# A change to a kernel

A Trainium2 kernel in Tile for eight cores. Each change is traced through the code before it is run; then its result is given, and at the end why.

## The inputs

From the reference program:

~~~python
kernel_name = 'mk_seq_preln_d1_jaxref_r8_1265df'
~~~

The reference program's inputs, by name, type and shape, before any split over the cores:

~~~text
L0_attn_normalized_resid_pre: bfloat16 [16, 512, 128]
L0_attn_Qs: bfloat16 [16, 128, 64]
L0_attn_Qbs: bfloat16 [16, 64]
L0_attn_Ks: bfloat16 [16, 128, 64]
L0_attn_Kbs: bfloat16 [16, 64]
L0_attn_Vs: bfloat16 [16, 128, 64]
L0_attn_Vbs: bfloat16 [16, 64]
L0_attn_O: bfloat16 [16, 64, 128]
L0_attn_Ob: bfloat16 [128]
L0_ffn_w_gate: bfloat16 [352, 128]
L0_ffn_w_up: bfloat16 [352, 128]
L0_ffn_w_down: bfloat16 [128, 352]
~~~

## The kernel

This version passes the check below. Lines that stand in the diff are not repeated here, as marked.

~~~python
# ... lines 1 to 6 stand in the diff
ACTF = mybir.ActivationFunctionType
X = mybir.AxisListType.X
BF = mybir.dt.bfloat16
F32 = mybir.dt.float32
F16 = mybir.dt.float16
FR = mybir.dt.float32r
I32 = mybir.dt.int32
H, D, K = 16, 128, 64
NB, S = 2, 512
I = 352
TWO22 = float(2 ** 22)
def input_shard_spec():
    return {"L0_attn_normalized_resid_pre": (("core_a", "core_b", "hbm"), None, None)}
def kernel(tc, ins, outs):
    nc = tc.nc
    x = ins["L0_attn_normalized_resid_pre"]
    Wq, Wk, Wv, O = (ins["L0_attn_" + n] for n in ("Qs", "Ks", "Vs", "O"))
# ... lines 24 to 296 stand in the diff
~~~

## The check

Each version is built for the chip and then run in the instruction-level simulator with its race detector on. The run must end, and the outputs must be finite and agree with the reference within bounds. A version can fail by a data race, a semaphore race, a deadlock, NaN or inf, wrong values, a read of memory that it has not written, or a refusal by the build. The simulator fills memory that was never written with NaN and refuses most reads of bytes that still belong to an earlier tile. Tile gives a tile its slot at its first write; tiles of one tag take their slots in the order in which the code first writes them, while other ready work may be reordered; a deadlock over slots is found when the kernel is built. The race detector takes semaphore waits and drains, with what follows from them, as order. Queue order serves between TensorE's matmuls and transposes, except in the row-tile case below; on another engine it does not order a compute instruction's write after an earlier compute instruction's read, whatever the distance. It also counts as data races, when nothing orders them, two engines on one PSUM bank and 32-partition quadrant, reads included; two matmuls from different row tiles of one tiling mode into one bank and quadrant; and two Pool instructions in which different Q7 cores both read or both write the same 16 partitions, the cores being counted from each operand's start partition. A wait on an engine's compute instruction covers its earlier compute instructions. Most reads of SBUF or PSUM bytes last written under another tensor's name are refused, padding included.

## Change 1, to the kernel above

~~~diff
--- before.py
+++ after.py
@@ -1,6 +1,5 @@
-import numpy as np
+import contextlib
 import concourse.bass as bass
-import concourse.tile as tile
 from concourse import mybir
 from concourse.masks import make_identity
 ALU = mybir.AluOpType
@@ -24,273 +23,359 @@
     bq, bk, bv, ob = (ins["L0_attn_" + n] for n in ("Qbs", "Kbs", "Vbs", "Ob"))
     wg, wu, wd = (ins["L0_ffn_" + n] for n in ("w_gate", "w_up", "w_down"))
     out = outs[0]
-    import contextlib
     with contextlib.ExitStack() as es:
         cst = es.enter_context(tc.tile_pool(name="cst", bufs=1))
+        wk1 = es.enter_context(tc.tile_pool(name="wk1", bufs=1))
         wk2 = es.enter_context(tc.tile_pool(name="wk2", bufs=2))
-        wk1 = es.enter_context(tc.tile_pool(name="wk1", bufs=1))
         psS = es.enter_context(tc.tile_pool(name="psS", bufs=2, space=bass.MemoryType.PSUM))
-        psZ = es.enter_context(tc.tile_pool(name="psZ", bufs=1, space=bass.MemoryType.PSUM))
+        psZ = es.enter_context(tc.tile_pool(name="psZ", bufs=2, space=bass.MemoryType.PSUM))
         psM = es.enter_context(tc.tile_pool(name="psM", bufs=2, space=bass.MemoryType.PSUM))
         x_sb = cst.tile([128, NB, 4, D], BF, name="x_sb")
-        for b in range(NB):
-            nc.sync.dma_start(out=x_sb[:, b], in_=x[b].rearrange("(t p) d -> p t d", p=128))
-        wq_sb = cst.tile([128, H, K], BF, name="wq_sb")
-        wk_sb = cst.tile([128, H, K], BF, name="wk_sb")
-        wv_sb = cst.tile([128, H, K], BF, name="wv_sb")
-        bqk_sb = cst.tile([16, D], BF, name="bqk_sb")
-        nc.scalar.dma_start(out=bqk_sb[0:8, :], in_=bq[:, :].rearrange("(a h) k -> a (h k)", h=2))
-        nc.scalar.dma_start(out=bqk_sb[8:16, :], in_=bk[:, :].rearrange("(a h) k -> a (h k)", h=2))
-        bv_sb = cst.tile([8, D], BF, name="bv_sb")
-        nc.scalar.dma_start(out=bv_sb[:], in_=bv[:, :].rearrange("(a h) k -> a (h k)", h=2))
-        for g in range(4):
-            nc.scalar.dma_start(out=wq_sb[:, 4 * g:4 * g + 4], in_=Wq[4 * g:4 * g + 4].rearrange("h d k -> d h k"))
-            nc.sync.dma_start(out=wk_sb[:, 4 * g:4 * g + 4], in_=Wk[4 * g:4 * g + 4].rearrange("h d k -> d h k"))
+        wq_sb = wk1.tile([128, H, K], BF, name="wq_sb")
+        wk_sb = wk1.tile([128, H, K], BF, name="wk_sb", tag="wk_sb")
+        wv_sb = wk1.tile([128, H, K], BF, name="wv_sb", tag="wv_sb")
+        o_sb = cst.tile([128, 8, D], BF, name="o_sb")
+        nc.sync.dma_start(out=x_sb[:, 0], in_=x[0].rearrange("(t p) d -> p t d", p=128))
+        bqk_sb = cst.tile([24, D], BF, name="bqk_sb")
         for g in range(2):
-            nc.sync.dma_start(out=wv_sb[:, 8 * g:8 * g + 8], in_=Wv[8 * g:8 * g + 8].rearrange("h d k -> d h k"))
-        o_sb = cst.tile([128, 8, D], BF, name="o_sb")
+            hs = slice(8 * g, 8 * g + 8)
+            nc.scalar.dma_start(out=wq_sb[:, hs], in_=Wq[hs].rearrange("h d k -> d h k"))
+            nc.sync.dma_start(out=wk_sb[:, hs], in_=Wk[hs].rearrange("h d k -> d h k"))
+        for j, t in enumerate((bq, bk, bv)):
+            nc.scalar.dma_start(out=bqk_sb[8 * j:8 * j + 8, :], in_=t[:, :].rearrange("(a h) k -> a (h k)", h=2))
+        for g in range(2):
+            hs = slice(8 * g, 8 * g + 8)
+            nc.sync.dma_start(out=wv_sb[:, hs], in_=Wv[hs].rearrange("h d k -> d h k"))
+        nc.sync.dma_start(out=x_sb[:, 1], in_=x[1].rearrange("(t p) d -> p t d", p=128))
         nc.scalar.dma_start(out=o_sb[:], in_=O[:, :, :].rearrange("(a h) k d -> (h k) a d", h=2))
         ob_sb = cst.tile([128, D], BF, name="ob_sb")
-        nc.gpsimd.dma_start(out=ob_sb[:], in_=ob[:].unsqueeze(0).to_broadcast([128, D]))
+        nc.sync.dma_start(out=ob_sb[:], in_=ob[:].unsqueeze(0).to_broadcast([128, D]))
         wf = cst.tile([128, 1120], BF, name="wf")
-        nc.gpsimd.memset(wf[:, 0:768], 0.0)
+        nc.vector.memset(wf[:, 0:768], 0.0)
         for j, w in ((0, wg), (1, wu)):
-            nc.gpsimd.dma_start(out=wf[:, 384 * j:384 * j + 256].rearrange("p (t d) -> p t d", t=2),
-                                in_=w[0:256, :].rearrange("(t p) d -> p t d", p=128))
-            nc.gpsimd.dma_start(out=wf[0:96, 384 * j + 256:384 * j + 384], in_=w[256:352, :])
-        nc.gpsimd.dma_start(out=wf[:, 768:1120], in_=wd[:, :])
-        wqr = cst.tile([128, H, K], FR, name="wqr")
-        wkr = cst.tile([128, H, K], FR, name="wkr")
-        wvr = cst.tile([128, H, K], FR, name="wvr")
-        orr = cst.tile([128, 8, D], FR, name="orr")
-        for g in range(4):
-            for dst, src in ((wqr, wq_sb), (wkr, wk_sb)):
-                nc.vector.tensor_copy(dst[:, 4 * g:4 * g + 4], src[:, 4 * g:4 * g + 4])
-            if g % 2:
-                nc.scalar.copy(wvr[:, 4 * g - 4:4 * g + 4], wv_sb[:, 4 * g - 4:4 * g + 4])
-        nc.gpsimd.tensor_copy(orr[:], o_sb[:])
+            nc.sync.dma_start(out=wf[:, 384 * j:384 * j + 256].rearrange("p (t d) -> p t d", t=2),
+                              in_=w[0:256, :].rearrange("(t p) d -> p t d", p=128))
+            nc.scalar.dma_start(out=wf[0:96, 384 * j + 256:384 * j + 384], in_=w[256:352, :])
+        nc.sync.dma_start(out=wf[:, 768:1120], in_=wd[:, :])
         ident = cst.tile([128, 128], BF, name="ident")
         make_identity(nc, ident[:])
         identr = cst.tile([128, 128], FR, name="identr")
         nc.vector.tensor_copy(identr[:], ident[:])
         identh = cst.tile([128, 128], F16, name="identh")
-        nc.vector.tensor_copy(identh[:], ident[:])
-        maskT = cst.tile([128, 128], BF, name="maskT")
+        nc.gpsimd.tensor_copy(identh[:], ident[:])
+        mhalf = cst.tile([128, 8], F32, name="mhalf")
+        nc.gpsimd.memset(mhalf[:], -0.5)
+        maskT = cst.tile([128, 4, 128], BF, name="maskT")
         nc.gpsimd.memset(maskT[:], 0.0)
-        nc.gpsimd.affine_select(out=maskT[:], in_=maskT[:], compare_op=ALU.is_ge, fill=-30000.0, base=0,
-                                pattern=[[1, 128]], channel_multiplier=-1)
+        nc.gpsimd.affine_select(out=maskT[:], in_=maskT[:], compare_op=ALU.is_ge, fill=-1e30, base=0,
+                                pattern=[[0, 4], [1, 128]], channel_multiplier=-1)
         vaug = cst.tile([128, NB * 4, H, 66], FR, name="vaug")
         ones = cst.tile([128, 256], BF, name="ones")
-        nc.gpsimd.memset(ones[:], 1.0)
-        nc.gpsimd.tensor_copy(vaug[:, :, :, K:66].rearrange("p t h k -> p (t h) k"), ones[:].rearrange("p (a k) -> p a k", k=2))
-        pt = psM.tile([128, 512], F32, name="pt", tag="m")
-        psb = psM.tile([128, 64], BF, name="psb", tag="m")
-        nc.tensor.transpose(psb[:, 0:16], bqk_sb[:], ident[0:16, 0:16])
-        nc.tensor.transpose(psb[:, 16:24], bv_sb[:], ident[0:8, 0:8])
-        bqkT = cst.tile([128, 16], F32, name="bqkT")
-        nc.vector.tensor_copy(bqkT[:], psb[:, 0:16])
-        bvT = cst.tile([128, 8, 128], BF, name="bvT")
-        nc.vector.tensor_copy(bvT[:], psb[:, 16:24].unsqueeze(2).to_broadcast([128, 8, 128]))
-        for j in range(8):
-            nc.tensor.matmul(pt[:, 0:128], lhsT=bvT[:, j], rhs=o_sb[:, j], start=(j == 0), stop=(j == 7))
-        cvec = cst.tile([128, D], F32, name="cvec")
-        nc.vector.tensor_tensor(cvec[:], pt[:, 0:128], ob_sb[:], op=ALU.add)
-        mhalf = cst.tile([128, 8], F32, name="mhalf")
-        nc.gpsimd.memset(mhalf[:], -0.5)
-        def quant(eng, src, ncol, dst, pool, tag, tie=1.0):
-            nb = ncol // 16
-            s3 = src.rearrange("p (n j) -> p n j", j=16)
-            am = pool.tile([128, nb], F32, name="am" + tag, tag="am" + tag)
-            nc.vector.tensor_reduce(am[:], s3, axis=X, op=ALU.max, apply_absolute_value=True)
-            sc = pool.tile([128, nb], F32, name="sc" + tag, tag="sc" + tag)
-            nc.vector.tensor_scalar(sc[:], am[:], 1.0 / 6.0, 1e-12, op0=ALU.mult, op1=ALU.max)
-            iv = pool.tile([128, nb], F32, name="iv" + tag, tag="iv" + tag)
-            nc.vector.reciprocal(iv[:], sc[:])
-            nc.vector.tensor_scalar(iv[:], iv[:], TWO22 * tie, None, op0=ALU.mult)
-            Y = pool.tile([128, ncol], F32, name="Y" + tag, tag="Y" + tag)
-            Y3 = Y[:].rearrange("p (n j) -> p n j", j=16)
-            eng.tensor_tensor(Y3, s3, iv[:].unsqueeze(2).to_broadcast([128, nb, 16]), op=ALU.mult)
-            y = pool.tile([128, ncol], F32, name="y" + tag, tag="y" + tag)
-            eng.tensor_scalar(y[:], Y[:], 2.0 ** -22, None, op0=ALU.mult)
-            t = y
-            A = Y
-            nc.vector.tensor_scalar(A[:].bitcast(I32), Y[:].bitcast(I32), 0x7FFFFFFF, None, op0=ALU.bitwise_and)
-            nc.vector.scalar_tensor_tensor(t[:], A[:], TWO22 + 2.0, y[:], op0=ALU.max, op1=ALU.add)
-            r = pool.tile([128, ncol], BF, name="r" + tag, tag="r" + tag)
-            nc.vector.scalar_tensor_tensor(r[:], A[:], TWO22 + 2.0, t[:], op0=ALU.max, op1=ALU.subtract)
-            ns = pool.tile([128, nb], F32, name="ns" + tag, tag="ns" + tag)
-            nc.vector.tensor_scalar(ns[:], sc[:], -1.0, None, op0=ALU.mult)
-            eng.tensor_tensor(dst.rearrange("p (n j) -> p n j", j=16), r[:].rearrange("p (n j) -> p n j", j=16),
-                              ns[:].unsqueeze(2).to_broadcast([128, nb, 16]), op=ALU.mult)
-        def layernorm(src, n, dst, tag):
-            st = wk2.tile([128, n, 6], F32, name="st" + tag, tag="st")
-            mv = wk2.tile([128, n, 2], F32, name="mv" + tag, tag="mv")
-            for i in range(n):
-                nc.vector.bn_stats(st[:, i], src[:, i])
+        nc.vector.memset(ones[:], 1.0)
+        nc.gpsimd.tensor_copy(vaug[:, :, :, K:66].rearrange("p t h k -> p (t h) k"),
+                              ones[:].rearrange("p (a k) -> p a k", k=2))
+        def ln_stats(srcs, tag):
+            n = len(srcs)
+            st = wk2.tile([128, n, 6], F32, name="st" + tag, tag="st" + tag)
+            mv = wk2.tile([128, n, 2], F32, name="mv" + tag, tag="mv" + tag)
+            for i, s in enumerate(srcs):
+                nc.vector.bn_stats(st[:, i], s)
             for i in range(n):
                 nc.vector.bn_aggr(mv[:, i], st[:, i])
-            rs = wk2.tile([128, n], F32, name="rs" + tag, tag="rs")
-            nc.gpsimd.tensor_scalar(rs[:], mv[:, :, 1], 1e-5, None, op0=ALU.add)
-            nc.gpsimd.tensor_tensor(rs[:], rs[:], mhalf[:, 0:n], op=ALU.pow)
-            for i in range(n):
-                nc.vector.tensor_scalar(dst[:, i], src[:, i], mv[:, i, 0:1], rs[:, i:i + 1],
+            ve = wk2.tile([128, n], F32, name="ve" + tag, tag="ve" + tag)
+            nc.vector.tensor_scalar(ve[:], mv[:, :, 1], 1e-5, None, op0=ALU.add)
+            rs = wk2.tile([128, n], F32, name="rs" + tag, tag="rs" + tag)
+            nc.gpsimd.tensor_tensor(rs[:], ve[:], mhalf[:, 0:n], op=ALU.pow)
+            return mv, rs
+        xnT = cst.tile([128, NB, S], FR, name="xnT")
+        def ln1(b):
+            mv, rs = ln_stats([x_sb[:, b, t] for t in range(4)], "a")
+            xn = wk1.tile([128, 4, D], FR, name="xn", tag="xn")
+            for t in range(4):
+                nc.vector.tensor_scalar(xn[:, t], x_sb[:, b, t], mv[:, t, 0:1], rs[:, t:t + 1],
                                         op0=ALU.subtract, op1=ALU.mult)
-        xnT = cst.tile([128, NB, S], FR, name="xnT")
-        for b in range(NB):
-            xn = wk2.tile([128, 4, D], FR, name="xn", tag="xn")
-            layernorm(x_sb[:, b], 4, xn, "a")
             pT = psM.tile([128, 4, 128], FR, name="pT", tag="m")
             for t in range(4):
                 nc.tensor.transpose(pT[:, t], xn[:, t], identr[:])
-            nc.vector.tensor_copy(xnT[:, b].rearrange("p (t q) -> p t q", t=4), pT[:])
-        xr = cst.tile([128, NB, 4, D], F32, name="xr")
-        nc.gpsimd.tensor_tensor(xr[:].rearrange("p b t d -> p (b t) d"), x_sb[:].rearrange("p b t d -> p (b t) d"),
-                                cvec[:].unsqueeze(1).to_broadcast([128, NB * 4, D]), op=ALU.add)
-        wgT = cst.tile([128, 384], F16, name="wgT")
-        wuT = cst.tile([128, 384], F16, name="wuT")
-        wdT = cst.tile([128, 3, 128], BF, name="wdT")
-        def prep_ffn_weights():
-            wfq = cst.tile([128, 1120], F16, name="wfq")
-            quant(nc.gpsimd, wf[:], 1120, wfq[:], wk1, "h", tie=1.0 - 2.0 ** -19)
-            for j, dst in ((0, wgT), (1, wuT)):
-                pw = psM.tile([128, 3, 128], F16, name="pw", tag="m")
-                for t in range(3):
-                    nc.tensor.transpose(pw[:, t], wfq[:, 384 * j + 128 * t:384 * j + 128 * t + 128], identh[:])
-                nc.vector.tensor_copy(dst[:].rearrange("p (t q) -> p t q", t=3), pw[:])
-            pw = psM.tile([128, 3, 128], F16, name="pw", tag="m")
-            for t in range(3):
-                n = 128 if t < 2 else 96
-                nc.tensor.transpose(pw[0:n, t], wfq[:, 768 + 128 * t:768 + 128 * t + n], identh[:])
-            nc.vector.tensor_copy(wdT[:, 0:2], pw[:, 0:2])
-            nc.vector.tensor_copy(wdT[0:96, 2], pw[0:96, 2])
-        zTs = {}
-        def vproj(b):
-            for t in range(4):
-                for c in range(2):
-                    pv = psM.tile([128, 512], F32, name="pv", tag="m")
-                    nc.tensor.matmul(pv[:], lhsT=xnT[:, b, t * 128:(t + 1) * 128],
-                                     rhs=wvr[:, 8 * c:8 * c + 8].rearrange("p h k -> p (h k)"), start=True, stop=True)
-                    nc.vector.tensor_copy(vaug[:, b * 4 + t, 8 * c:8 * c + 8, 0:K], pv[:].rearrange("p (h k) -> p h k", k=K))
-        rl_all = cst.tile([128, NB, 8, 2, 4], F32, name="rl_all")
+            nc.scalar.copy(xnT[:, b].rearrange("p (t q) -> p t q", t=4), pT[:])
+        wqr = cst.tile([128, H, K], FR, name="wqr")
+        wkr = cst.tile([128, H, K], FR, name="wkr")
+        wvr = cst.tile([128, H, K], FR, name="wvr")
+        orr = cst.tile([128, 8, D], FR, name="orr")
+        qTs = cst.tile([128, NB, 8, S], FR, name="qTs")
+        kTs = cst.tile([128, NB, 8, S], FR, name="kTs")
+        bqkT = cst.tile([128, 24], F32, name="bqkT")
         def qkproj(b, hp):
-            qT = wk2.tile([128, S], FR, name="qT", tag="qT")
-            kT = wk2.tile([128, S], FR, name="kT", tag="kT")
-            for dst, w, o in ((qT, wqr, 0), (kT, wkr, 8)):
+            for dst, w, o in ((qTs, wqr, 0), (kTs, wkr, 8)):
                 pp = psM.tile([128, 512], F32, name="pp", tag="m")
                 nc.tensor.matmul(pp[:], lhsT=w[:, 2 * hp:2 * hp + 2].rearrange("p h k -> p (h k)"), rhs=xnT[:, b],
                                  start=True, stop=True)
-                nc.vector.tensor_scalar(dst[:], pp[:], bqkT[:, o + hp:o + hp + 1], None, op0=ALU.add)
-            return qT, kT
-        def scores(b, hp, qT, kT):
-            P = []
-            for c in range(3):
-                ps = psS.tile([128, 2, 512], F32, name="ps", tag="s")
-                w = 512 if c < 2 else 256
-                segs = {0: [(0, 0, 512)], 1: [(1, 0, 384), (3, 384, 128)], 2: [(2, 0, 256)]}[c]
-                for kb, off, n in segs:
-                    for hh in range(2):
-                        pr = slice(64 * hh, 64 * hh + 64)
-                        nc.tensor.matmul(ps[:, hh, off:off + n], lhsT=kT[pr, kb * 128:kb * 128 + 128],
-                                         rhs=qT[pr, kb * 128:512], start=(off == 0), stop=False,
-                                         skip_group_check=True)
-                for kb, off, n in segs:
-                    for hh in range(2):
-                        nc.tensor.matmul(ps[:, hh, off:off + 128], lhsT=ident[:], rhs=maskT[:], start=False, stop=True,
-                                         skip_group_check=True)
-                pp = wk2.tile([128, 2, w], FR, name="P%d" % c, tag="P%d" % c)
-                nc.scalar.activation(pp[:], ps[:, :, 0:w], ACTF.Exp, scale=0.125)
-                P.append(pp)
+                if o == 0:
+                    nc.vector.tensor_scalar(dst[:, b, hp], pp[:], bqkT[:, o + hp:o + hp + 1], None, op0=ALU.add)
+                else:
+                    nc.scalar.activation(dst[:, b, hp], pp[:], ACTF.Identity, bias=bqkT[:, o + hp:o + hp + 1])
+        def vproj(b, t):
+            for c in range(2):
+                pv = psM.tile([128, 512], F32, name="pv", tag="m")
+                nc.tensor.matmul(pv[:], lhsT=xnT[:, b, t * 128:(t + 1) * 128],
+                                 rhs=wvr[:, 8 * c:8 * c + 8].rearrange("p h k -> p (h k)"), start=True, stop=True)
+                dst = vaug[:, b * 4 + t, 8 * c:8 * c + 8, 0:K]
+                if c == 0:
+                    nc.vector.tensor_copy(dst, pv[:].rearrange("p (h k) -> p h k", k=K))
+                else:
+                    nc.scalar.copy(dst, pv[:].rearrange("p (h k) -> p h k", k=K))
+        def pairs_per_slot(qb):
+            return {0: 4, 1: 2, 2: 1, 3: 1}[qb]
+        def slot_scores(b, qb, hps):
+            W = (qb + 1) * 128
+            n = len(hps)
+            ps = psS.tile([128, 2, 512], F32, name="ps", tag="s")
+            for i, hp in enumerate(hps):
+                for kb in range(qb + 1):
+                    o = i * W + kb * 128
+                    for par in range(2):
+                        pr = slice(64 * par, 64 * par + 64)
+                        nc.tensor.matmul(ps[:, par, o:o + 128], lhsT=kTs[pr, b, hp, kb * 128:kb * 128 + 128],
+                                         rhs=qTs[pr, b, hp, qb * 128:qb * 128 + 128],
+                                         start=(i == 0 and kb == 0), stop=False, skip_group_check=True)
+            for par in range(2):
+                dst = ps[:, par, 0:n * W].rearrange("p (n w) -> p n w", n=n)[:, :, qb * 128:qb * 128 + 128]
+                nc.tensor.matmul(dst, lhsT=ident[:], rhs=maskT[:, 0:n], start=False, stop=True, skip_group_check=True)
+            P = wk2.tile([128, 2, 512], FR, name="P", tag="P")
+            nc.scalar.activation(P[:, :, 0:n * W], ps[:, :, 0:n * W], ACTF.Exp, scale=0.125)
             return P
-        def av(b, hp, P):
-            pz = psZ.tile([128, 2, 512], F32, name="pz", tag="z")
-            for hh in range(2):
-                for qb in range(4):
+        zcur = {}
+        rl_all = cst.tile([128, NB * 4, H], F32, name="rl_all")
+        def slot_av(b, qb, hps, P, post):
+            W = (qb + 1) * 128
+            for i, hp in enumerate(hps):
+                g, gi = divmod(hp, 3)
+                npair = 3 if g < 2 else 2
+                if gi == 0:
+                    zcur[0] = psZ.tile([128, 6, 66], F32, name="pz", tag="z")
+                pz = zcur[0]
+                for par in range(2):
                     for kb in range(qb + 1):
-                        if kb == 0:
-                            l = P[0][:, hh, qb * 128:qb * 128 + 128]
-                        elif kb == 1:
-                            l = P[1][:, hh, (qb - 1) * 128:qb * 128]
-                        elif kb == 2:
-                            l = P[2][:, hh, (qb - 2) * 128:(qb - 1) * 128]
-                        else:
-                            l = P[1][:, hh, 384:512]
-                        nc.tensor.matmul(pz[:, hh, qb * 66:qb * 66 + 66], lhsT=l, rhs=vaug[:, b * 4 + kb, 2 * hp + hh],
-                                         start=(kb == 0), stop=(kb == qb))
-            z4 = pz[:, :, 0:264].rearrange("p h (q c) -> p h q c", c=66)
-            rl = rl_all[:, b, hp]
-            nc.vector.reciprocal(rl, z4[:, :, :, 64])
-            zn = wk2.tile([128, 4, 2, K], FR, name="zn", tag="zn")
-            nc.vector.tensor_tensor(zn[:].rearrange("p q h k -> p h q k"), z4[:, :, :, 0:K],
-                                    rl.unsqueeze(3).to_broadcast([128, 2, 4, K]), op=ALU.mult)
-            pT = psM.tile([128, 4, 128], FR, name="pTz", tag="m")
-            for qb in range(4):
-                nc.tensor.transpose(pT[:, qb], zn[:, qb].rearrange("p h k -> p (h k)"), identr[:])
-            nc.vector.tensor_copy(zTs[b][:, hp].rearrange("p (t q) -> p t q", t=4), pT[:])
+                        o = i * W + kb * 128
+                        nc.tensor.matmul(pz[:, gi * 2 + par], lhsT=P[:, par, o:o + 128],
+                                         rhs=vaug[:, b * 4 + kb, 2 * hp + par], start=(kb == 0), stop=(kb == qb))
+                if gi == npair - 1:
+                    nh = 2 * npair
+                    rl = rl_all[:, b * 4 + qb, 6 * g:6 * g + nh]
+                    nc.vector.reciprocal(rl, pz[:, 0:nh, 64])
+                    zn = wk2.tile([128, 6, K], FR, name="zn", tag="zn")
+                    nc.vector.tensor_tensor(zn[:, 0:nh], pz[:, 0:nh, 0:K], rl.unsqueeze(2).to_broadcast([128, nh, K]),
+                                            op=ALU.mult)
+                    post(g, npair, zn)
         x2 = cst.tile([128, NB, 4, D], F32, name="x2")
-        ybf = cst.tile([128, NB, 4, D], BF, name="ybf")
-        def oproj(b):
-            po = psM.tile([128, 4, 128], F32, name="po", tag="m")
-            for qb in range(4):
-                for hp in range(8):
-                    nc.tensor.matmul(po[:, qb], lhsT=zTs[b][:, hp, qb * 128:qb * 128 + 128], rhs=orr[:, hp],
-                                     start=(hp == 0), stop=(hp == 7))
-            nc.vector.tensor_tensor(x2[:, b], po[:], xr[:, b], op=ALU.add)
-        def ffn(b):
-            xn2 = wk1.tile([128, 4, D], F32, name="xn2", tag="xn2")
-            layernorm(x2[:, b], 4, xn2, "f")
-            xq = wk2.tile([128, 4 * D], F16, name="xq", tag="xq")
-            quant(nc.vector, xn2[:].rearrange("p t d -> p (t d)"), 4 * D, xq[:], wk1, "h")
-            pT = psM.tile([128, 4, 128], F16, name="pTx", tag="m")
-            for t in range(4):
-                nc.tensor.transpose(pT[:, t], xq[:, t * 128:t * 128 + 128], identh[:])
-            xqT = wk2.tile([128, 4, 128], F16, name="xqT", tag="xqT")
-            nc.vector.tensor_copy(xqT[:], pT[:])
-            h = wk1.tile([128, 4, I], F32, name="h", tag="h")
-            for t in range(4):
-                pg = psS.tile([128, 2, 512], F32, name="pg", tag="s")
-                nc.tensor.matmul(pg[:, 0, 0:I], lhsT=xqT[:, t], rhs=wgT[:, 0:I], start=True, stop=True)
-                nc.tensor.matmul(pg[:, 1, 0:I], lhsT=xqT[:, t], rhs=wuT[:, 0:I], start=True, stop=True)
-                th = wk2.tile([128, I], F32, name="th", tag="th")
-                nc.scalar.activation(th[:], pg[:, 0, 0:I], ACTF.Tanh, scale=0.5)
-                u = wk2.tile([128, I], F32, name="u", tag="u")
-                nc.vector.scalar_tensor_tensor(u[:], th[:], 1.0, pg[:, 0, 0:I], op0=ALU.add, op1=ALU.mult)
-                nc.vector.scalar_tensor_tensor(h[:, t], u[:], 0.5, pg[:, 1, 0:I], op0=ALU.mult, op1=ALU.mult)
-            hq = wk1.tile([128, 4, I], BF, name="hq", tag="hq")
-            quant(nc.vector, h[:].rearrange("p t i -> p (t i)"), 4 * I, hq[:].rearrange("p t i -> p (t i)"), wk1, "h")
-            po = psZ.tile([128, 4, 128], F32, name="pd", tag="z")
-            for t in range(4):
-                pT = psM.tile([128, 3, 128], BF, name="pTh", tag="m")
-                for c in range(3):
-                    n = 128 if c < 2 else 96
-                    nc.tensor.transpose(pT[0:n, c], hq[:, t, c * 128:c * 128 + n], ident[:])
-                hqT = wk2.tile([128, 3, 128], BF, name="hqT", tag="hqT")
-                nc.scalar.copy(hqT[:, 0:2], pT[:, 0:2])
-                nc.scalar.copy(hqT[0:96, 2], pT[0:96, 2])
-                for c in range(3):
-                    n = 128 if c < 2 else 96
-                    nc.tensor.matmul(po[:, t], lhsT=hqT[0:n, c], rhs=wdT[0:n, c], start=(c == 0), stop=(c == 2))
-            nc.vector.tensor_tensor(ybf[:, b], po[:], x2[:, b], op=ALU.add)
-        every = cst.tile([128, NB, 8, 512], BF, name="every")
-        def send(b):
-            with tc.collective(replica_groups=[list(range(8))], shared_outs=[every[:, b]], sems=1) as cc:
-                (recv,) = cc.sems
-                cc.remote_dma_broadcast_einops(every[:, b], ybf[:, b].rearrange("p t d -> p (t d)"), remote_sem=recv,
-                                               repeat="R p f -> S p R f")
-                cc.wait_inc(recv, 16, acquire=[every[:, b]])
-            for r in range(8):
-                nc.sync.dma_start(out=out[2 * r + b].rearrange("(t p) d -> p t d", p=128),
-                                  in_=every[:, b, r].rearrange("p (t d) -> p t d", t=4))
-        vproj(0)
-        for b in range(NB):
-            zTs[b] = wk2.tile([128, 8, S], FR, name="zT", tag="zT")
-            for hp in range(8):
-                qT, kT = qkproj(b, hp)
-                P = scores(b, hp, qT, kT)
-                av(b, hp, P)
-                if b == 0 and hp == 1:
-                    vproj(1)
-                if b == 0 and hp == 3:
-                    prep_ffn_weights()
-            oproj(b)
-            ffn(b)
-            send(b)
+        ybf = cst.tile([128, 8, D], BF, name="ybf")
+        def make_post(b, qb, q):
+            zT = wk2.tile([128, 8, 128], FR, name="zT", tag="zT")
+            def post(g, npair, zn):
+                def f():
+                    pT = psM.tile([128, 3, 128], FR, name="pTz", tag="m")
+                    for j in range(npair):
+                        nc.tensor.transpose(pT[:, j], zn[:, 2 * j:2 * j + 2].rearrange("p h k -> p (h k)"), identr[:])
+                    nc.scalar.copy(zT[:, 3 * g:3 * g + npair], pT[:, 0:npair])
+                q.append(f)
+                if g == 2:
+                    def o():
+                        po = psM.tile([128, 128], F32, name="po", tag="m")
+                        for hp in range(8):
+                            nc.tensor.matmul(po[:], lhsT=zT[:, hp], rhs=orr[:, hp], start=(hp == 0), stop=(hp == 7))
+                        nc.vector.tensor_tensor(x2[:, b, qb], po[:], x2[:, b, qb], op=ALU.add)
+                    q.append(o)
+            return post
+        def quant_steps(src, ncol, dst, tag, tie=1.0):
+            nb = ncol // 16
+            v = {}
+            r3 = lambda ap: ap.rearrange("p (n j) -> p n j", j=16)
+            def s1():
+                am = wk2.tile([128, nb], F32, name="am" + tag, tag="am" + tag)
+                nc.vector.tensor_reduce(am[:], r3(src), axis=X, op=ALU.max, apply_absolute_value=True)
+                s22 = wk2.tile([128, nb], F32, name="s22" + tag, tag="s22" + tag)
+                nc.vector.tensor_scalar(s22[:], am[:], 2.0 ** -22 / 6.0 / tie, 1e-12 * 2.0 ** -22, op0=ALU.mult, op1=ALU.max)
+                iv = wk2.tile([128, nb], F32, name="iv" + tag, tag="iv" + tag)
+                nc.vector.reciprocal(iv[:], s22[:])
+                v["ns"] = wk2.tile([128, nb], F32, name="ns" + tag, tag="ns" + tag)
+                nc.vector.tensor_scalar(v["ns"][:], am[:], -1.0 / 6.0, -1e-12, op0=ALU.mult, op1=ALU.min)
+                v["Y"] = wk1.tile([128, ncol], F32, name="Y" + tag, tag="Y" + tag)
+                nc.gpsimd.tensor_tensor(r3(v["Y"][:]), r3(src), iv[:].unsqueeze(2).to_broadcast([128, nb, 16]), op=ALU.mult)
+            def s2():
+                Y = v["Y"]
+                y = wk1.tile([128, ncol], F32, name="y" + tag, tag="y" + tag)
+                nc.scalar.mul(y[:], Y[:], 2.0 ** -22)
+                nc.vector.tensor_scalar(Y[:].bitcast(I32), Y[:].bitcast(I32), 0x7FFFFFFF, None, op0=ALU.bitwise_and)
+                nc.vector.scalar_tensor_tensor(y[:], Y[:], TWO22 + 2.0, y[:], op0=ALU.max, op1=ALU.add)
+                r = wk1.tile([128, ncol], BF, name="r" + tag, tag="r" + tag)
+                nc.vector.scalar_tensor_tensor(r[:], Y[:], TWO22 + 2.0, y[:], op0=ALU.max, op1=ALU.subtract)
+                nc.gpsimd.tensor_tensor(r3(dst), r3(r[:]), v["ns"][:].unsqueeze(2).to_broadcast([128, nb, 16]), op=ALU.mult)
+            return [s1, s2]
+        wgT = cst.tile([128, 384], F16, name="wgT")
+        wuT = cst.tile([128, 384], F16, name="wuT")
+        wdT = cst.tile([128, 3, 128], F16, name="wdT")
+        wfq = wk1.tile([128, 1120], F16, name="wfq", tag="wk_sb")
+        def wprep_steps():
+            def tr(j, dst):
+                def f():
+                    pw = psM.tile([128, 3, 128], F16, name="pw", tag="m")
+                    for t in range(3):
+                        n = 128 if (t < 2 or j < 2) else 96
+                        nc.tensor.transpose(pw[0:n, t], wfq[:, 384 * j + 128 * t:384 * j + 128 * t + n], identh[:])
+                    if j < 2:
+                        nc.vector.tensor_copy(dst[:].rearrange("p (t q) -> p t q", t=3), pw[:])
+                    else:
+                        nc.vector.tensor_copy(dst[:, 0:2], pw[:, 0:2])
+                        nc.vector.tensor_copy(dst[0:96, 2], pw[0:96, 2])
+                return f
+            out = []
+            for c in range(2):
+                sl = slice(560 * c, 560 * c + 560)
+                out += quant_steps(wf[:, sl], 560, wfq[:, sl], "h", tie=1.0 - 2.0 ** -19)
+            return out + [tr(0, wgT), tr(1, wuT), tr(2, wdT)]
+        evs = [cst.tile([128, 8, n, D], BF, name="ev%d" % i) for i, n in enumerate((2, 2, 2, 1, 1))]
+        def ffn_steps(u, blks, cc):
+            n = len(blks)
+            v = {}
+            steps = []
+            def f1():
+                v["ln"] = ln_stats([x2[:, b, t] for b, t in blks], "f")
+            def f2():
+                mv, rs = v["ln"]
+                for i, (b, t) in enumerate(blks):
+                    nc.vector.tensor_scalar(xn2[:, i], x2[:, b, t], mv[:, i, 0:1], rs[:, i:i + 1],
+                                            op0=ALU.subtract, op1=ALU.mult)
+            xn2 = wk2.tile([128, n, D], F32, name="xn2", tag="xn2")
+            xq = wk2.tile([128, n, D], F16, name="xq", tag="xq")
+            steps += [f1, f2]
+            steps += quant_steps(xn2[:].rearrange("p t d -> p (t d)"), n * D, xq[:].rearrange("p t d -> p (t d)"), "x")
+            xqT = wk2.tile([128, n, 128], F16, name="xqT", tag="xqT")
+            def f3():
+                pT = psM.tile([128, n, 128], F16, name="pTx", tag="m")
+                for i in range(n):
+                    nc.tensor.transpose(pT[:, i], xq[:, i], identh[:])
+                nc.scalar.copy(xqT[:], pT[:])
+            steps.append(f3)
+            h = wk1.tile([128, n, I], F32, name="h", tag="h")
+            def f4(i):
+                def f():
+                    pg = psM.tile([128, 512], F32, name="pg", tag="m")
+                    nc.tensor.matmul(pg[:, 0:I], lhsT=xqT[:, i], rhs=wgT[:, 0:I], start=True, stop=True)
+                    pu = psM.tile([128, 512], F32, name="pu", tag="m")
+                    nc.tensor.matmul(pu[:, 0:I], lhsT=xqT[:, i], rhs=wuT[:, 0:I], start=True, stop=True)
+                    th = wk2.tile([128, I], F32, name="th", tag="th")
+                    nc.scalar.activation(th[:], pg[:, 0:I], ACTF.Tanh, scale=0.5)
+                    nc.vector.scalar_tensor_tensor(th[:], th[:], 1.0, pg[:, 0:I], op0=ALU.add, op1=ALU.mult)
+                    nc.vector.scalar_tensor_tensor(h[:, i], th[:], 0.5, pu[:, 0:I], op0=ALU.mult, op1=ALU.mult)
+                return f
+            steps += [f4(i) for i in range(n)]
+            hq = wk1.tile([128, n, I], F16, name="hq", tag="hq")
+            steps += quant_steps(h[:].rearrange("p t i -> p (t i)"), n * I, hq[:].rearrange("p t i -> p (t i)"), "h")
+            def f5(i):
+                def f():
+                    pT = psM.tile([128, 3, 128], F16, name="pTh", tag="m")
+                    for c in range(3):
+                        m = 128 if c < 2 else 96
+                        nc.tensor.transpose(pT[0:m, c], hq[:, i, c * 128:c * 128 + m], identh[:])
+                    hqT = wk2.tile([128, 3, 128], F16, name="hqT", tag="hqT")
+                    nc.vector.tensor_copy(hqT[:, 0:2], pT[:, 0:2])
+                    nc.vector.tensor_copy(hqT[0:96, 2], pT[0:96, 2])
+                    v["hqT"] = hqT
+                return f
+            def f6(i):
+                b, t = blks[i]
+                def f():
+                    hqT = v["hqT"]
+                    po = psM.tile([128, 128], F32, name="pd", tag="m")
+                    for c in range(3):
+                        m = 128 if c < 2 else 96
+                        nc.tensor.matmul(po[:], lhsT=hqT[0:m, c], rhs=wdT[0:m, c], start=(c == 0), stop=(c == 2))
+                    nc.vector.tensor_tensor(ybf[:, base + i], po[:], x2[:, b, t], op=ALU.add)
+                return f
+            base = (0, 2, 4, 6, 7)[u]
+            for i in range(n):
+                steps += [f5(i), f6(i)]
+            def f7():
+                ev = evs[u]
+                cc.remote_dma_broadcast_einops(ev[:].rearrange("p r t d -> p r (t d)"),
+                                               ybf[:, base:base + n].rearrange("p t d -> p (t d)"),
+                                               remote_sem=cc.sems[u], repeat="R p f -> S p R f")
+                cc.wait_inc(cc.sems[u], 16, acquire=[ev[:]])
+                for i, (b, t) in enumerate(blks):
+                    eng = (nc.sync, nc.scalar)[i] if u == 4 else nc.sync
+                    eng.dma_start(out=out[:, t * 128:t * 128 + 128, :].rearrange("(r b) p d -> b p r d", b=2)[b],
+                                  in_=ev[:, :, i])
+            steps.append(f7)
+            return steps
+        ln1(0)
+        for g in range(2):
+            hs = slice(8 * g, 8 * g + 8)
+            nc.vector.tensor_copy(wqr[:, hs], wq_sb[:, hs])
+            nc.gpsimd.tensor_copy(wkr[:, hs], wk_sb[:, hs])
+        psb = psM.tile([128, 24], BF, name="psb", tag="m")
+        nc.tensor.transpose(psb[:], bqk_sb[:], ident[0:24, 0:24])
+        nc.vector.tensor_copy(bqkT[:], psb[:])
+        nc.vector.tensor_copy(wvr[:, 0:8], wv_sb[:, 0:8])
+        nc.gpsimd.tensor_copy(wvr[:, 8:16], wv_sb[:, 8:16])
+        for hp in range(8):
+            qkproj(0, hp)
+            if hp == 3:
+                ln1(1)
+        vproj(0, 0)
+        nc.gpsimd.tensor_copy(orr[:], o_sb[:])
+        def cvec_step():
+            pt = psM.tile([128, 128], F32, name="pt", tag="m")
+            bvT = wk1.tile([128, 8, 128], BF, name="bvT", tag="wv_sb")
+            nc.vector.tensor_copy(bvT[:], bqkT[:, 16:24].unsqueeze(2).to_broadcast([128, 8, 128]))
+            for j in range(8):
+                nc.tensor.matmul(pt[:], lhsT=bvT[:, j], rhs=o_sb[:, j], start=(j == 0), stop=(j == 7))
+            cvec = cst.tile([128, D], F32, name="cvec")
+            nc.vector.tensor_tensor(cvec[:], pt[:], ob_sb[:], op=ALU.add)
+            nc.gpsimd.tensor_tensor(x2[:].rearrange("p b t d -> p (b t) d"), x_sb[:].rearrange("p b t d -> p (b t) d"),
+                                    cvec[:].unsqueeze(1).to_broadcast([128, NB * 4, D]), op=ALU.add)
+        blocks = [(0, 0), (0, 1), (1, 0), (1, 1), (0, 2), (1, 2), (0, 3), (1, 3)]
+        with tc.collective(replica_groups=[list(range(8))], shared_outs=[e[:] for e in evs], sems=5) as cc:
+            qa, qb_, qf = [], [], []
+            qa += [lambda: vproj(0, 1), cvec_step]
+            qa += [(lambda hp=hp: qkproj(1, hp)) for hp in range(8)]
+            qa += [(lambda t=t: vproj(1, t)) for t in range(2)]
+            qa += [lambda: vproj(0, 2), lambda: vproj(1, 2), lambda: vproj(0, 3), lambda: vproj(1, 3)]
+            wp = wprep_steps()
+            pend = []
+            ffn_after = {1: (0, [(0, 0), (0, 1)]), 3: (1, [(1, 0), (1, 1)]), 5: (2, [(0, 2), (1, 2)]),
+                         6: (3, [(0, 3)]), 7: (4, [(1, 3)])}
+            need_a = {2: 12, 4: 16}
+            na = len(qa)
+            def run(q, k):
+                for _ in range(min(k, len(q))):
+                    q.pop(0)()
+            prev = None
+            for bi, (b, qb) in enumerate(blocks):
+                if bi == 2:
+                    run(qa, max(0, 12 - (na - len(qa))))
+                if bi == 4:
+                    run(qa, len(qa))
+                post = make_post(b, qb, qb_)
+                npp = pairs_per_slot(qb)
+                for s in range(0, 8, npp):
+                    hps = list(range(s, s + npp))
+                    P = slot_scores(b, qb, hps)
+                    if prev is not None:
+                        slot_av(*prev)
+                    prev = (b, qb, hps, P, post)
+                    run(qa, 2 if bi < 2 else 1)
+                    run(qb_, 1)
+                    if bi >= 1:
+                        run(wp, 1)
+                    run(qf, 2)
+                if bi - 1 in ffn_after:
+                    pass
+                slot_av(*prev)
+                prev = None
+                run(qb_, len(qb_))
+                if bi in ffn_after:
+                    u, blks = ffn_after[bi]
+                    if u == 0:
+                        run(wp, len(wp))
+                    qf += ffn_steps(u, blks, cc)
+            run(qf, len(qf))
~~~

### Trace

1. Hunks in order.
 - Imports: `numpy` and `tile` go, and `contextlib` moves to the top.
 - Pools: `psZ` gets `bufs=2`.
 - Loads: `wq_sb`, `wk_sb`, `wv_sb` move to `wk1`; biases share `bqk_sb` [24,128]; loads are redistributed over sync and scalar.
 - Mask: [128,4,128] filled with -1e30.
 - Projections: `qTs`, `kTs` become whole-kernel tiles.
 - Attention: one query block at a time (`slot_scores`, `slot_av`, `make_post`).
 - Quantizer: `quant_steps`, with Pool and ScalarE work.
 - Weight prep: `wfq` shares tag `wk_sb`; `bvT` shares tag `wv_sb`.
 - FFN: closures in queue `qf`.
 - Sending: one collective, `sems=5`, five `evs`.
 - Driver: `qa`, `qb_`, `wp`, `qf`.

2. Names: do the unchanged lines need `np` or `tile`? The printed constants and `input_shard_spec` use neither. `out = []` in `wprep_steps` is local to it, and `f7` closes over the kernel's `out`. `base` is assigned after `f6` is defined but before any step runs. No name is missing.

3. PSUM: `psS` is 2 x 2 banks, `psZ` 2 x 1 (6*66*4 = 1584 bytes), `psM` 2 x 1. The total is 8 banks, which fits exactly.

4. SBUF, in bytes per partition.
 - `cst`: vaug 33792, qTs and kTs 65536, evs 64*256 = 16384, four FR weights 16384, xnT 4096, x2 4096, x_sb, o_sb and ybf 6144, wf 2240, three FFN weights 2304, maskT 1024, the rest about 3200: 155200.
 - `wk1`: 2048+2240+2048+2048, x quantizer 2560, h quantizer 7040, h and hq 4224: 22208.
 - `wk2`: P 4096, zT 4096, zn 1536, th 1408, xn2 1024, hqT 768, xq and xqT 1024, small tiles about 1200: 15152, doubled 30304.
 - The sum is 207712, plus about 352 for 32-byte padding: 208064. The Trainium skill's SBUF page gives 224 - 16 = 208 KiB usable, 212992 bytes. It fits with about 4.9 KB left.

5. Scores. For qb=0, W=128, n=4 and `o` is 0,128,256,384 in each `par` bank. For qb=1, W=256, n=2. For qb=2, W=384, n=1. For qb=3, W=512, n=1. `start=(i == 0 and kb == 0)` is issued once per bank; do the other blocks add to stale data? The PSUM page says a first matmul clears the whole bank's bits and a later one overwrites where the bit is clear. The columns are disjoint, so each block overwrites, and the mask then adds on `i*W + qb*128`, the kb=qb block. Among the 64-row score matmuls, row tile 0 always writes bank `par` 0 and row tile 64 writes bank 1, so different row tiles of that tiling mode do not meet in a bank. Exp reads only `0:n*W`, all written.

6. Mask value: -1e30 fits bf16; a zero of `ident` times it is zero; Exp of -1.25e29 is 0. The diagonal guarantees a positive row sum. No infinity appears.

7. `slot_av`: hp 0..7 gives g=0,0,0,1,1,1,2,2 and gi=0,1,2,0,1,2,0,1. Does a new `start` on another column of `pz` damage an open group? Each (gi, par) finishes its `kb` loop before the next begins, so only finished sums lose their bits and the data stays. Reads of `pz[:, 0:nh]` cover 6, 6, 4 heads, all written. `rl_all` slices 0:6, 6:12, 12:16 match.

8. Do the delayed closures block slots? In block 0, slot 1's `slot_av` handles hp 0..3 and queues f0, which `run(qb_, 1)` emits. The closing `slot_av` writes the second and third `zn` after f0 is issued, so two buffers suffice. In block 1, g0 queues at slot 2 and g1 at slot 3, each drained at once. In eight-slot blocks the same holds, and each block ends with `run(qb_, len(qb_))`, so at most two `zT` are live. `P` has two: scores of the next slot precede the old `slot_av`. f4 takes two "m" banks, each released by work that needs no third.

9. Are projections ready? `qa` has 16 entries. Block 0 pops 4 (vproj(0,1), cvec, two qkproj); block 1 pops 8, total 12, covering qkproj(1,0..7) and vproj(1,0..1). Block 2 is (1,0), block 3 (1,1): covered. `bi == 4` drains the rest. `cvec_step` writes `x2` before the first `o` adds to it. vproj(0,0) and the ones columns of `vaug` precede block 0.

10. Shared tags: `bvT` follows `wv_sb`, whose last readers are the `wvr` copies; `wfq` follows `wk_sb`, last read by the `wkr` copies. All of both new tiles is written before reading: `wfq` in 0:560 and 560:1120. The release of the old tile orders them. `wf` rows 96..127 of the third subtiles come from the memset.

11. Quantizer values: `s22 = am*2^-22/6/tie`, so `iv` equals the old `2^22*tie/sc` up to rounding; `ns` is -max(am/6, 1e-12). `nc.scalar.mul` reads Y before the in-place AND; the tracked write-after-read orders ScalarE and VectorE. For zero blocks, iv is about 4e18 and Y is 0. Chunk width 560 is 35 whole groups. hq and wdT now both fp16 match `identh`, with more mantissa than bf16. The Pool operands all lie in SBUF and start at partition 0, so Q7 cores keep their own partitions.

12. FFN order: u=0 enters after block 1, after `run(wp, len(wp))`. It has 14 steps, blocks 2 and 3 run 12, and u=1 queues behind. The single-buffered `Yh`, `h`, `hq` are thus used in sequence, and `v["hqT"]` is set by f5(i) just before f6(i).

13. Collective: do waits mix increments? Each u uses its own `cc.sems[u]`, one broadcast and one `wait_inc(..., 16)`, the count that the former single broadcast used with the same [128, 8, f] form. Each `ev` has its own name and buffer, is listed in `shared_outs` and acquired before the output DMA. `(r b) p d -> b p r d` indexed by b gives [p, r, d], matching `ev[:, :, i]`; row 2r+b is as before. All cores send in the same order, so a send precedes each wait. `run(qf, len(qf))` lies inside the `with`.

14. Bias path: `bqk_sb` rows 0..23 are all loaded; a transpose to 24 bf16 columns is an even count, so every pair is an aligned word. `bvT` comes from fp32 copies of bf16 values, exact.

15. Weighing: no certain fault is found. The riskiest new accesses are the shared score banks with one `start`, closed by `start=(i == 0 and kb == 0)` and disjoint `o`, and the five broadcasts, closed by `cc.wait_inc(cc.sems[u], 16, acquire=[ev[:]])`. The remaining risk is the tight SBUF total and the long-lived collective. A pass is forecast.

Verdict before the run: it passes the check (chance of passing: 75 in 100).

### Result

The version passed the check.

## Why change 1 passed

A near version was refused by the build:

~~~text
ValueError: Not enough space for pool "wk2" with 56.9375 kb per partition, max_allocated=0 in MemoryType.SB. There was 40.09375 kb per partition left
Pool allocated at kernel.py:36
~~~

From that version to this one (the hunks that bear on the fault; 2 others are left out):

~~~diff
--- before.py
+++ after.py
@@ -34,6 +33,6 @@
         x_sb = cst.tile([128, NB, 4, D], BF, name="x_sb")
         wq_sb = wk1.tile([128, H, K], BF, name="wq_sb")
-        wk_sb = wk1.tile([128, H, K], BF, name="wk_sb")
-        wv_sb = wk1.tile([128, H, K], BF, name="wv_sb")
+        wk_sb = wk1.tile([128, H, K], BF, name="wk_sb", tag="wk_sb")
+        wv_sb = wk1.tile([128, H, K], BF, name="wv_sb", tag="wv_sb")
         o_sb = cst.tile([128, 8, D], BF, name="o_sb")
         nc.sync.dma_start(out=x_sb[:, 0], in_=x[0].rearrange("(t p) d -> p t d", p=128))
@@ -170,5 +169,4 @@
                     post(g, npair, zn)
         x2 = cst.tile([128, NB, 4, D], F32, name="x2")
-        xr = cst.tile([128, NB, 4, D], F32, name="xr")
         ybf = cst.tile([128, 8, D], BF, name="ybf")
         def make_post(b, qb, q):
@@ -186,5 +184,5 @@
                         for hp in range(8):
                             nc.tensor.matmul(po[:], lhsT=zT[:, hp], rhs=orr[:, hp], start=(hp == 0), stop=(hp == 7))
-                        nc.vector.tensor_tensor(x2[:, b, qb], po[:], xr[:, b, qb], op=ALU.add)
+                        nc.vector.tensor_tensor(x2[:, b, qb], po[:], x2[:, b, qb], op=ALU.add)
                     q.append(o)
             return post
@@ -202,13 +200,13 @@
                 v["ns"] = wk2.tile([128, nb], F32, name="ns" + tag, tag="ns" + tag)
                 nc.vector.tensor_scalar(v["ns"][:], am[:], -1.0 / 6.0, -1e-12, op0=ALU.mult, op1=ALU.min)
-                v["Y"] = wk2.tile([128, ncol], F32, name="Y" + tag, tag="Y" + tag)
+                v["Y"] = wk1.tile([128, ncol], F32, name="Y" + tag, tag="Y" + tag)
                 nc.gpsimd.tensor_tensor(r3(v["Y"][:]), r3(src), iv[:].unsqueeze(2).to_broadcast([128, nb, 16]), op=ALU.mult)
             def s2():
                 Y = v["Y"]
-                y = wk2.tile([128, ncol], F32, name="y" + tag, tag="y" + tag)
+                y = wk1.tile([128, ncol], F32, name="y" + tag, tag="y" + tag)
                 nc.scalar.mul(y[:], Y[:], 2.0 ** -22)
                 nc.vector.tensor_scalar(Y[:].bitcast(I32), Y[:].bitcast(I32), 0x7FFFFFFF, None, op0=ALU.bitwise_and)
                 nc.vector.scalar_tensor_tensor(y[:], Y[:], TWO22 + 2.0, y[:], op0=ALU.max, op1=ALU.add)
-                r = wk2.tile([128, ncol], BF, name="r" + tag, tag="r" + tag)
+                r = wk1.tile([128, ncol], BF, name="r" + tag, tag="r" + tag)
                 nc.vector.scalar_tensor_tensor(r[:], Y[:], TWO22 + 2.0, y[:], op0=ALU.max, op1=ALU.subtract)
                 nc.gpsimd.tensor_tensor(r3(dst), r3(r[:]), v["ns"][:].unsqueeze(2).to_broadcast([128, nb, 16]), op=ALU.mult)
@@ -217,5 +215,5 @@
         wuT = cst.tile([128, 384], F16, name="wuT")
         wdT = cst.tile([128, 3, 128], F16, name="wdT")
-        wfq = cst.tile([128, 1120], F16, name="wfq")
+        wfq = wk1.tile([128, 1120], F16, name="wfq", tag="wk_sb")
         def wprep_steps():
             def tr(j, dst):
@@ -259,5 +257,5 @@
                 nc.scalar.copy(xqT[:], pT[:])
             steps.append(f3)
-            h = wk2.tile([128, n, I], F32, name="h", tag="h")
+            h = wk1.tile([128, n, I], F32, name="h", tag="h")
             def f4(i):
                 def f():
@@ -272,5 +270,5 @@
                 return f
             steps += [f4(i) for i in range(n)]
-            hq = wk2.tile([128, n, I], F16, name="hq", tag="hq")
+            hq = wk1.tile([128, n, I], F16, name="hq", tag="hq")
             steps += quant_steps(h[:].rearrange("p t i -> p (t i)"), n * I, hq[:].rearrange("p t i -> p (t i)"), "h")
             def f5(i):
@@ -328,5 +326,5 @@
         def cvec_step():
             pt = psM.tile([128, 128], F32, name="pt", tag="m")
-            bvT = cst.tile([128, 8, 128], BF, name="bvT")
+            bvT = wk1.tile([128, 8, 128], BF, name="bvT", tag="wv_sb")
             nc.vector.tensor_copy(bvT[:], bqkT[:, 16:24].unsqueeze(2).to_broadcast([128, 8, 128]))
             for j in range(8):
@@ -334,5 +332,5 @@
             cvec = cst.tile([128, D], F32, name="cvec")
             nc.vector.tensor_tensor(cvec[:], pt[:], ob_sb[:], op=ALU.add)
-            nc.gpsimd.tensor_tensor(xr[:].rearrange("p b t d -> p (b t) d"), x_sb[:].rearrange("p b t d -> p (b t) d"),
+            nc.gpsimd.tensor_tensor(x2[:].rearrange("p b t d -> p (b t) d"), x_sb[:].rearrange("p b t d -> p (b t) d"),
                                     cvec[:].unsqueeze(1).to_broadcast([128, NB * 4, D]), op=ALU.add)
         blocks = [(0, 0), (0, 1), (1, 0), (1, 1), (0, 2), (1, 2), (0, 3), (1, 3)]
~~~

Space in SBUF is where this rewrite could most easily have broken. The builder's message decides: in the near version pool "wk2" wanted 56.9375 KiB (58304 bytes, 29152 per buffer) with 40.09375 KiB (41056 bytes) left, a shortfall of 17248 bytes.

The lines that differ close it. `v["Y"] = wk1.tile(...)`, and `y`, `r`, `h`, `hq` likewise, leave the pool of two buffers. The h set is 2816+2816+1408, the x set 1024+1024+512, `h` and `hq` 2816+1408: 13824 bytes. So `wk2` falls to 15328 per buffer, 30656 in all.

`wk1` grows by 13824, plus 192 because `wfq` (2240) shares tag `wk_sb` (2048). Constants shrink by 8384: `xr` 4096, `wfq` 2240, `bvT` 2048. From the message, `wk2` then has 41056 + 8384 - 13824 - 192 = 35424 bytes, leaving 4768 spare.

The sharing is sound in order. `wk_sb` and `wv_sb` are last read by the `wkr` and `wvr` copies before `wfq` and `bvT` are written, and `x2` receives the residual once before each block's `x2[:, b, qb]` is added in place. One buffer for `Y` and `h` suffices because FFN units leave `qf` in sequence.

On a chip. No chip run of this version is shown, and a pass in the simulator leaves that open.

The trace in hindsight. The forecast was right. Step 4 decided it, with step 10 on the shared tags and step 12 on the single buffers. Its `wk1` total of 22208 recounts exactly. Its `wk2` figure, 30304, with the 352 that it adds for 32-byte padding, comes to 30656, which is what the message implies once 13824 bytes leave each buffer. Its margin of 4928 bytes sits beside 4768 derived from the message; the step said about. The drain that step 9 names at `bi == 4` finds `qa` already empty: blocks 2 and 3 pop its last four entries. The pass settles the doubts left in step 15: the tight total at the build, and the long-lived collective for the simulator only. No step rested on left-out lines.

To carry over. When a rewrite keeps projections for the whole kernel and double-buffers its work tiles, add every pool in bytes with its buffer count; for each tile moved to one buffer or a shared tag, check that the old tile's last reader comes before the new first write.
